# A change to a kernel

A Trainium2 kernel in raw Bass. Each change is traced through the code before it is run; then its result is given, and at the end why.

## The inputs

From the reference program:

~~~python
kernel_name = 'mk_perceiver_d1_seqx_r4_0f7a23'
~~~

The reference program's inputs, by name, type and shape:

~~~text
x: float32 [8, 64, 256]
ctx_1024: float32 [8, 1601, 256]
mask_BxSxS2_bf0: bool [8, 64, 1601]
L0_xattn_Wq: float32 [256, 256]
L0_xattn_bq: float32 [256]
L0_xattn_Wk: float32 [256, 256]
L0_xattn_bk: float32 [256]
L0_xattn_Wv: float32 [256, 256]
L0_xattn_bv: float32 [256]
L0_xattn_Wo: float32 [256, 256]
L0_xattn_bo: float32 [256]
L0_attn_Wq: float32 [16, 16, 256]
L0_attn_bq: float32 [16, 16]
L0_attn_Wk: float32 [16, 16, 256]
L0_attn_bk: float32 [16, 16]
L0_attn_Wv: float32 [16, 16, 256]
L0_attn_bv: float32 [16, 16]
L0_attn_Wo: float32 [256, 256]
L0_attn_bo: float32 [256]
L0_ffn_W_r: float32 [256, 256]
L0_ffn_W_k: float32 [256, 256]
L0_ffn_W_v: float32 [256, 256]
L0_ffn_mu_r: float32 [256]
L0_ffn_mu_k: float32 [256]
~~~

## The kernel

This version passes the check below. Parts that the changes do not touch are left out, as marked.

~~~python
import concourse.bass as bass
from concourse import mybir
from contextlib import ExitStack
F32 = mybir.dt.float32
F32R = mybir.dt.float32r
BF16 = mybir.dt.bfloat16
I32 = mybir.dt.int32
U8 = mybir.dt.uint8
ALU = mybir.AluOpType
ACT = mybir.ActivationFunctionType
AX = mybir.AxisListType
P = 128
C_ID, C_PAIR, C_HEAD, C_SIDE = 0, 128, 160, 168
CONSTS = 176
class Ring:
    def __init__(self, banks, filled, freed, per_batch=0):
        self.banks, self.filled, self.freed = banks, filled, freed
        self.n, self.turns = len(banks), per_batch // len(banks)
    def bank(self, u):
        return self.banks[u % self.n]
    def count(self, u, batch):
        return batch * self.turns + u // self.n if self.turns else u // self.n
    def wait_free(self, eng, u, batch=0):
        if u >= self.n:
            eng.wait_ge(self.freed[u % self.n], self.count(u, batch))
    def wait_filled(self, eng, u, batch=0):
        eng.wait_ge(self.filled[u % self.n], self.count(u, batch) + 1)
    def last_fills(self, us):
        last = {}
        for u in us:
            last[u % self.n] = u
        return [(n, u // self.n + 1) for n, u in last.items()]
    def wait_taken(self, eng, us, batch=0):
        for n, count in self.last_fills(us):
            eng.wait_ge(self.freed[n], batch * self.turns + count if self.turns else count)
def perceiver_layer(
    nc, x, ctx, mask, Wq, bq, Wk, bk, Wv, bv, Wo, bo,
    sWq, sbq, sWk, sbk, sWv, sbv, sWo, sbo, fWr, fWk, fWv, mu_r, mu_k, consts, out,
):
    B, LQ, D = x.shape
    LK = ctx.shape[1]
    H = 16
    DK = D // H
    DH = D // P
    G = H // 2
    PAIR = 2 * DK
    KT = -(-LK // P)
    KTAIL = LK - (KT - 1) * P
    KPAD = KT * P
    CH = 402
    NCH = 4
    KS = NCH * CH
    T = B * LQ
    TJ = T // P
    LAST = B - 1
    QSCALE = -1.0 / DK ** 0.5
    MASKED = 2.0 ** 60
    PADDED = 2.0 ** 100
    EPS = 1e-5
    RSQRT_SEED = 0x5F3759DF
    assert T % P == 0 and KS >= LK and CH % 2 == 0 and 2 * LQ == P
    PT_TILES = [range(0, 4), range(4, 7), range(7, 10), range(10, 13)]
    NV = NC = (KT + 1) // 2
    NK = DH * NCH
    SIDE = [
        [("V", 0), ("V", 1), ("V", 2)],
        [("V", 3), ("V", 4), ("V", 5)],
        [("V", 6), ("C", 0), ("C", 1), ("C", 2), ("C", 3)],
        [("C", 4), ("C", 5), ("C", 6)],
        [("K", 0), ("K", 1), ("K", 2)],
        [("K", 3), ("K", 4), ("K", 5)],
        [("K", 6), ("K", 7)],
        [],
    ]
    NW = 7
    SIDE_LAST = [
        SIDE[0],
        SIDE[1],
        [("V", 6), ("W", 0), ("W", 1), ("Y", 0)],
        [("W", 2), ("Y", 1)],
        [("W", 3), ("W", 4), ("X", 0), ("Y", 2)],
        [("W", 5), ("W", 6), ("X", 1)],
        [("X", 2), ("QK", 0)],
        [("QK", 1), ("QK", 2)],
    ]
    EARLY = TJ - 1
    def uses(side):
        order = []
        for g in range(G):
            order += [("PT", g, f) for f in range(len(PT_TILES))] + side[g]
        return {item: n for n, item in enumerate(order)}
    USE, USE_LAST = uses(SIDE), uses(SIDE_LAST)
    PER = len(USE)
    FIRST = [("X", 0), ("X", 1), ("Q", 0), ("Q", 1)] + [("C", n) for n in range(NC)] + [("K", n) for n in range(NK)]
    FUSE = {item: n for n, item in enumerate(FIRST)}
    BASE = len(FIRST)
    STAGES = ["Y", "X", "QK", "V", "S0", "S1", "T0", "T1", "O", "OT", "Y2", "X3", "F", "FV"]
    SKEW = [0, 1, 2, 2]
    TAIL = sorted(((n, j) for n in range(len(STAGES)) for j in range(TJ) if j >= EARLY or n >= 3),
                  key=lambda nj: (nj[0] + SKEW[nj[1]], nj[1]))
    TAIL = [(STAGES[n], j) for n, j in TAIL]
    TUSE = {item: n for n, item in enumerate(TAIL)}
    with ExitStack() as stack:
        def sb(name, shape, dt):
            return stack.enter_context(nc.sbuf_tensor(name, shape, dt))
        def sem(name):
            return stack.enter_context(nc.semaphore(name))
# ... lines 108 to 123 left out
        attnT = sb("attnT", [P, DH, T], F32)
        xres = sb("xres", [P, TJ, D], F32)
        cst = sb("cst", [P, CONSTS], F32)
        cols = sb("cols", [P, 2, DH], F32)
# ... lines 128 to 133 left out
        recipT = sb("recipT", [P, P], F32)
        prod = sb("prod", [P, 2, LQ], F32)
        stats = sb("stats", [P, TJ, 6], F32)
        mv = sb("mv", [P, TJ, 2], F32)
        rstd = sb("rstd", [P, TJ], F32)
        newton = sb("newton", [P, 5, TJ], F32)
        newton_bits = sb("newton_bits", [P, 1, TJ], I32)
        sbv_col = sb("sbv_col", [P, 3, DH], F32)
        sbo_row = sb("sbo_row", [P, D], F32)
# ... lines 143 to 145 left out
        head_mask = cst[:, C_HEAD:C_HEAD + H // DH]
# ... lines 147 to 152 left out
        def part(flat, at, *shape):
            size = 1
            for s in shape:
                size *= s
            v = flat[:, at:at + size]
            if len(shape) == 2:
                return v.rearrange("p (a b) -> p a b", b=shape[1])
            if len(shape) == 3:
                return v.rearrange("p (a b c) -> p a b c", b=shape[1], c=shape[2])
            return v.rearrange("p (a b c d) -> p a b c d", b=shape[1], c=shape[2], d=shape[3])
# ... lines 163 to 169 left out
        score_banks = stack.enter_context(nc.psum_tensor("score_banks", [P, NCH, 512], F32))
        ring_banks = [stack.enter_context(nc.psum_tensor(f"ring{n}", [P, 512], F32)) for n in range(3)]
        pv_bank = stack.enter_context(nc.psum_tensor("pv_bank", [P, 512], F32))
        q_dram = nc.dram_tensor("q_stacks", (B, 3 * PAIR, G, P), F32, kind="Internal").ap()
# ... lines 174 to 198 left out
        prod_ready = sem("prod_ready")
        pv_free = sem("pv_free")
        ring = Ring(ring_banks, [sem(f"filled{n}") for n in range(3)], [sem(f"freed{n}") for n in range(3)], PER)
        tail_banks = [score_banks[:, n, :] for n in range(NCH)] + [r[:, :] for r in ring_banks] + [pv_bank[:, :]]
        tring = Ring(tail_banks, [sem(f"tfilled{n}") for n in range(8)], [sem(f"tfreed{n}") for n in range(8)])
        assert PER % 3 == 0
        def use(item, last=False):
            return BASE + (USE_LAST if last else USE)[item]
        w_nat = part(flat_k, 0, NW, DH, D)
        wT6 = part(flat_c, 0, 6, DH, D)
        wT1 = sb("wT1", [P, DH, D], F32)
        def wT(n):
            return wT6[:, n] if n < 6 else wT1
        W_Q, W_K, W_V, W_O, W_FR, W_FK, W_FV = range(NW)
        HH = H // DH
        VW = DK + 1
        at_k = NW * DH * D
        xn2 = part(flat_k, at_k, TJ, D)
        xnT2 = part(flat_k, at_k + TJ * D, TJ, DH, P)
        q2T = part(flat_k, 0, TJ, DH, P)
        k2T = part(flat_k, TJ * D, TJ, DH, P)
        xrT = part(flat_k, 2 * TJ * D, TJ, DH, P)
        xkT = part(flat_p, TJ * 2 * D, TJ, DH, P)
        k2_diag = part(flat_pT, 0, 2 * DH * 2, HH, LQ)
        p2T = part(flat_pT, 2 * DH * 2 * HH * LQ, 2 * DH, 4, P)
        p2 = part(flat_p, 0, 2 * DH, HH, LQ)
        v2 = part(flat_v, 0, TJ * 2, G, 2 * VW)
        o2 = part(flat_v, TJ * 2 * G * 2 * VW, TJ, D)
        kaT, gate = xnT2, xn2
        xn2_ready = sem("xn2_ready")
        diag_ready = [sem("diag_ready0"), sem("diag_ready1")]
        ones_ready = sem("ones_ready")
        p2_ready = [sem("p2_ready0"), sem("p2_ready1")]
        xn3_ready = sem("xn3_ready")
        scaled_ready = sem("scaled_ready")
        relu_ready = sem("relu_ready")
        ka_ready = sem("ka_ready")
        sum_ready = sem("sum_ready")
        def wait_qk(eng, j):
            if j < EARLY:
                ring.wait_taken(eng, [use(("QK", j), True)], LAST)
            else:
                tring.wait_taken(eng, [TUSE["QK", j]])
        max2 = sb("max2", [P, TJ, DH, HH], F32)
        recip2 = sb("recip2", [P, TJ, H], F32)
        block = stack.enter_context(nc.Block())
        @block.sync
        def _(sp):
            sp.dma_start(xres[:, :, :], x.rearrange("(j b) q d -> (b q) j d", b=2)).then_inc(x_loaded, 16)
            sp.dma_start(cst[:, :], consts).then_inc(x_loaded, 16)
            def load_context(b):
                src = ctx[b] if type(b) is int else \
                    ctx.rearrange("b s d -> (b s d)")[bass.ds(b, LK * D)].rearrange("(s d) -> s d", d=D)
                sp.dma_start(context[:, 0:KT - 1, :],
                             src[0:(KT - 1) * P, :].rearrange("(t p) d -> p t d", p=P)).then_inc(context_loaded, 16)
                sp.dma_start(context[0:KTAIL, KT - 1, :], src[(KT - 1) * P:LK, :]).then_inc(context_loaded, 16)
            def load_mask(b):
                for h2 in range(2):
                    src = mask[b] if type(b) is int else \
                        mask.rearrange("b q s -> (b q s)")[bass.ds(b, LQ * LK)].rearrange("(q s) -> q s", s=LK)
                    sp.dma_start(mask_b[h2 * LQ:(h2 + 1) * LQ, :], src).then_inc(mask_loaded, 16)
            def load_q(b, second):
                lo = second * G // 2
                src = q_dram[b] if type(b) is int else \
                    q_dram.rearrange("b r g c -> (b r g c)")[bass.ds(b, 3 * PAIR * G * P)]\
                    .rearrange("(r g c) -> r g c", g=G, c=P)
                sp.dma_start(q_stack[:, lo:lo + G // 2, :].bitcast(F32), src[:, lo:lo + G // 2, :])\
                  .then_inc(q_second_loaded if second else q_first_loaded, 16)
            def stack_keys(half):
                for p in range(4):
                    g = 4 * half + p
                    for n, which in enumerate((0, 0, 1)):
                        sp.dma_start(k_stack[n * PAIR:(n + 1) * PAIR, g, :].bitcast(F32),
                                     keysT[p * PAIR:(p + 1) * PAIR, which, half, :])\
                          .then_inc(stacked[g], 16)
# ... lines 274 to 294 left out
            def body(b, more):
                def known(v):
                    return v if type(v) is int else sp.snap(v)
# ... lines 298 to 313 left out
                if more:
                    sp.wait_ge(ring.filled[use(("C", NC - 1)) % 3], transposed)
                    sp.nop(nofuse=True)
                    load_context(context_at)
# ... lines 318 to 333 left out
            for n, w in enumerate((sWq, sWk, sWv, sWo, fWr, fWk, fWv)):
                w = w.rearrange("h d e -> (h d) e") if len(w.shape) == 3 else w
                sp.dma_start(w_nat[:, n], w.rearrange("(t p) n -> p t n", p=P)).then_inc(tail_w_loaded, 16)
            out_t = out.rearrange("(j b) q d -> (b q) j d", b=2)
            for j in range(TJ):
                sp.wait_ge(sum_ready, j + 1)
                sp.dma_start(out_t[:, j, :], xres[:, j, :]).then_inc(out_stored, 16)
            sp.wait_ge(out_stored, 16 * TJ)
        @block.gpsimd
        def _(pool):
            for n, v in enumerate((bq, bk)):
                pool.dma_start(cols[:, n, :], v.rearrange("(t p) -> p t", p=P),
                               allow_slow_non_contiguous=True).then_inc(small_loaded, 16)
            for n in range(2):
                pool.dma_start(bv_row[:, n, :], bv.rearrange("(a n) -> a n", a=1).broadcast_to([P, D]))\
                    .then_inc(small_loaded, 16)
            pool.dma_start(bo_row[:, :], bo.rearrange("(a n) -> a n", a=1).broadcast_to([P, D])).then_inc(small_loaded, 16)
            pool.dma_start(wo[:, :, :], Wo.rearrange("(t p) n -> p t n", p=P)).then_inc(small_loaded, 16)
            for n, v in enumerate((sbq, sbk, sbv)):
                pool.dma_start(sbv_col[:, n, :], v.rearrange("h d -> (h d)").rearrange("(t p) -> p t", p=P),
                               allow_slow_non_contiguous=True)\
                    .then_inc(small_loaded, 16)
            pool.dma_start(sbo_row[:, :], sbo.rearrange("(a n) -> a n", a=1).broadcast_to([P, D]))\
                .then_inc(small_loaded, 16)
            for n, v in enumerate((mu_r, mu_k)):
                pool.dma_start(mus[:, n, 0, :], v.rearrange("(t p) -> p t", p=P),
                               allow_slow_non_contiguous=True).then_inc(small_loaded, 16)
            pool.memset(ctxT_hi[:, :, LK:KPAD].bitcast(F32), 0.0).then_inc(pads_ready, 1)
            pool.memset(ctxT_lo[:, :, LK:KPAD].bitcast(F32), 0.0).then_inc(pads_ready, 1)
            pool.memset(mask_add[:, LK:KS], PADDED).then_inc(pads_ready, 1)
            for j in range(TJ):
                if j == 0:
                    pool.wait_ge(pv_free, 2 * B + 1)
                wait_qk(pool, j)
                if j >= 2:
                    tring.wait_filled(pool, TUSE["S1", j - 2])
                for b2 in range(2):
                    nc.gpsimd.tensor_tensor(
                        k2_diag[:, (j % 2) * 4 + 2 + b2],
                        k2T[:, j, 1, b2 * LQ:(b2 + 1) * LQ].unsqueeze(1).broadcast_to([P, HH, LQ]),
                        head_mask.unsqueeze(2).broadcast_to([P, HH, LQ]), ALU.mult).then_inc(diag_ready[1], 1)
        SMALL = 16 * 12
        PADS = 3
        @block.scalar
        def _(act):
            def copy(dst, src):
                return nc.scalar.activation(dst, src, ACT.Copy)
            def context_hi(n, u, b):
                tiles = min(2, KT - 2 * n)
                width = P * tiles if n < NC - 1 else KTAIL
                ring.wait_filled(act, u, b)
                src = ring.bank(u)[:, :].rearrange("p (t k) -> p t k", t=DH)[:, :, 0:width]
                copy(ctxT_hi[:, :, 2 * n * P:2 * n * P + width], src).then_inc(hi_ready, 1)
            def keys_hi(n, u, b, first=False):
                half, c = divmod(n, NCH)
                ring.wait_filled(act, u, b)
                if c == 0 and not first:
                    for g in range(4 * half, 4 * half + 4):
                        act.wait_ge(stacked[g], (b + 1) * 48)
                nc.scalar.activation(keysT[:, 0, half, c * CH:(c + 1) * CH].bitcast(F32R), ring.bank(u)[:, 0:CH],
                                     ACT.Identity, bias=cols[:, 1, half:half + 1]).then_inc(hi_ready, 1)
            def exps(b, g):
                s = b * G + g
                act.wait_ge(masked_ready, s + 1)
                nc.scalar.activation(probs[:, g % 2, 0:KS], probs[:, g % 2, 0:KS], ACT.Exp,
                                     bias=xmin[:, g % 2:g % 2 + 1], scale=-1.0,
                                     accum_out=psums[:, g:g + 1]).then_inc(probs_ready, 1)
            def take_qk(j, bank, freed):
                for n, dst in enumerate((q2T, k2T)):
                    for half in range(DH):
                        at = (n * DH + half) * P
                        last = nc.scalar.activation(dst[:, j, half], bank[:, at:at + P], ACT.Identity,
                                                    bias=sbv_col[:, n, half:half + 1])
                last.then_inc(freed, 1)
# ... lines 408 to 416 left out
            def body(b, last):
                for g in range(G):
                    for f, tiles in enumerate(PT_TILES):
                        u = use(("PT", g, f), last)
                        ring.wait_filled(act, u, b)
                        bank = ring.bank(u)
                        done = copy(probsT[:, g % 4, tiles[0]:tiles[-1] + 1, :],
                                    bank[:, 0:len(tiles) * P].rearrange("p (t c) -> p t c", c=P))
                        if g % 4 == 3 and f == len(PT_TILES) - 1:
                            done = copy(recipT[:, :], bank[:, 3 * P:4 * P])
                        done.then_inc(ring.freed[u % 3], 1)
# ... lines 428 to 450 left out
            body(LAST, True)
            act.wait_ge(pv_free, 2 * B + 1)
            for stage, j in TAIL:
                u = TUSE[stage, j]
                if stage in ("Y", "O", "Y2", "FV"):
                    continue
                tring.wait_filled(act, u)
                bank, freed = tring.bank(u), tring.freed[u % tring.n]
                if stage == "X":
# ... lines 460 to 469 left out
                elif stage in ("S0", "S1"):
                    half = int(stage[1])
                    tring.wait_taken(act, [u])
                    rows = p2[:, (j % 2) * 2 + half]
                    nc.scalar.activation(rows, rows, ACT.Exp, scale=DK ** -0.5).then_inc(p2_ready[half], 1)
                elif stage in ("T0", "T1"):
                    if j >= 2:
                        tring.wait_filled(act, TUSE["O", j - 2])
                    copy(p2T[:, (j % 2) * 2 + int(stage[1])], bank[:, :].rearrange("p (g c) -> p g c", c=P))                        .then_inc(freed, 1)
                elif stage == "OT":
# ... lines 480 to 496 left out
        def _(dve):
            steps = [0]
            def link(ins):
                steps[0] += 1
                ins.then_inc(dve_step, 1)
                dve.wait_ge(dve_step, steps[0])
            def layernorm(tiles, dst, ready):
                j0, n = tiles[0], len(tiles)
                for j in tiles:
                    last = nc.vector.bn_stats(stats[:, j, :], xres[:, j, :])
                link(last)
                for j in tiles:
                    last = nc.vector.bn_aggr(mv[:, j, :], stats[:, j, :])
                link(last)
                v = [newton[:, i, 0:n] for i in range(3)]
                y, t, bits = newton[:, 3, 0:n], newton[:, 4, 0:n], newton_bits[:, 0, 0:n]
                link(nc.vector.tensor_scalar(v[0], mv[:, j0:j0 + n, 1], EPS, None, ALU.add))
                nc.vector.tensor_scalar(v[1], v[0], 0.25, None, ALU.mult)
                nc.vector.tensor_scalar(v[2], v[0], 0.0625, None, ALU.mult)
                link(nc.vector.tensor_scalar(bits, v[0].bitcast(I32), 1, None, ALU.logical_shift_right))
                link(nc.vector.tensor_scalar(y.bitcast(I32), bits, -1, RSQRT_SEED, ALU.mult, ALU.add))
                for i in range(3):
                    if n == 1:
                        link(nc.vector.scalar_tensor_tensor(out=t, in0=y, scalar=v[i], in1=y, op0=ALU.mult, op1=ALU.mult))
                    else:
                        link(nc.vector.tensor_tensor(t, y, y, ALU.mult))
                        link(nc.vector.tensor_tensor(t, t, v[i], ALU.mult))
                    link(nc.vector.scalar_tensor_tensor(out=y, in0=t, scalar=-3.0, in1=y, op0=ALU.add, op1=ALU.mult))
                link(nc.vector.tensor_scalar(rstd[:, j0:j0 + n], y, -0.125, None, ALU.mult))
                for j in tiles:
                    nc.vector.tensor_scalar(dst[:, j, :], xres[:, j, :], mv[:, j, 0:1], rstd[:, j:j + 1],
                                            ALU.subtract, ALU.mult).then_inc(ready, 1)
            def output_projected(j, bank, freed, wait_sum):
                nc.vector.tensor_tensor(xres[:, j, :], bank[:, 0:D], xres[:, j, :], ALU.add).then_inc(freed, 1)
                wait_sum()
                layernorm([j], xn2, xn2_ready)
                nc.vector.tensor_tensor(xres[:, j, :], xres[:, j, :], sbo_row[:, :], ALU.add)
            dve.wait_ge(x_loaded, 32)
            layernorm(range(TJ), xn, xn_ready)
            dve.wait_ge(w_loaded, 48)
            link(nc.vector.tensor_copy(wk_hi[:, :, :], w_raw[:, 1]))
            nc.vector.tensor_tensor(wk_lo[:, :, :], w_raw[:, 1], wk_hi[:, :, :], ALU.subtract).then_inc(weights_ready, 1)
            dve.wait_ge(small_loaded, SMALL)
            nc.vector.tensor_scalar(mus[:, :, 1, :], mus[:, :, 0, :], -1.0, 1.0, ALU.mult, ALU.add)
            for half in range(DH):
                u = FUSE["Q", half]
                ring.wait_filled(dve, u)
                nc.vector.tensor_scalar(qT[:, half, :], ring.bank(u)[:, :], cols[:, 0, half:half + 1], QSCALE,
                                        ALU.add, ALU.mult).then_inc(ring.freed[u % 3], 1)
            ring.wait_taken(dve, [FUSE["Q", half] for half in range(DH)])
            for h2 in range(2):
                for half in range(DH):
                    last = nc.vector.tensor_scalar(q_pair[:, half, :, h2, :],
                                                   qT[:, half, :].rearrange("p (b q) -> p b q", q=LQ),
                                                   side_mask[:, h2:h2 + 1], None, ALU.mult)
            link(last)
            flat = [v.rearrange("p a b c d -> p (a b c d)") for v in (q_pair, q_pair_hi, q_pair_lo)]
# ... lines 554 to 556 left out
            def make_mask(b):
                dve.wait_ge(mask_loaded, (b + 1) * 32)
                nc.vector.tensor_scalar(mask_add[:, 0:LK], mask_b[:, :], MASKED, None, ALU.mult).then_inc(mask_ready, 1)
                dve.wait_ge(mask_ready, b + 1)
            def context_lo(n, u, b, at):
                tiles = min(2, KT - 2 * n)
                width = P * tiles if n < NC - 1 else KTAIL
                dve.wait_ge(hi_ready, at)
                src = ring.bank(u)[:, :].rearrange("p (t k) -> p t k", t=DH)[:, :, 0:width]
                nc.vector.tensor_tensor(ctxT_lo[:, :, 2 * n * P:2 * n * P + width], src,
                                        ctxT_hi[:, :, 2 * n * P:2 * n * P + width], ALU.subtract)\
                    .then_inc(ring.freed[u % 3], 1)
            def keys_lo(n, u, b, at):
                half, c = divmod(n, NCH)
                dve.wait_ge(hi_ready, at)
                nc.vector.scalar_tensor_tensor(
                    out=keysT[:, 1, half, c * CH:(c + 1) * CH].bitcast(F32R), in0=ring.bank(u)[:, 0:CH],
                    scalar=cols[:, 1, half:half + 1], in1=keysT[:, 0, half, c * CH:(c + 1) * CH],
                    op0=ALU.add, op1=ALU.subtract).then_inc(ring.freed[u % 3], 1)
            def mask_scores(b, g):
                dve.wait_ge(scores_ready, b * G + g + 1)
                dve.nop(nofuse=True)
                nc.vector.tensor_tensor_reduce(
                    out=probs[:, g % 2, 0:KS].rearrange("p (n c) -> p n c", n=NCH),
                    in0=score_banks[:, :, 0:CH], in1=mask_add[:, :].rearrange("p (n c) -> p n c", n=NCH),
                    scale=1.0, scalar=3.0e38, op0=ALU.add, op1=ALU.min,
                    accum_out=xmin[:, g % 2:g % 2 + 1]).then_inc(masked_ready, 1)
            HI = NC + NK
# ... lines 585 to 588 left out
            for n in range(NK):
                keys_lo(n, FUSE["K", n], 0, NC + n + 1)
            for j in range(TJ):
                last = nc.vector.tensor_tensor(xres[:, j, :], xres[:, j, :], bo_row[:, :], ALU.add)
            link(last)
            nc.vector.memset(probs[:, :, KS:KPAD], 0.0).then_inc(pv_free, 1)
            dve.wait_ge(pv_free, 1)
            dve.wait_ge(pads_ready, PADS)
            make_mask(0)
            mask_scores(0, 0)
            def body(b, last):
                made = 0
                for g in range(G):
# ... lines 602 to 606 left out
                    for kind, n in (SIDE_LAST if last else SIDE)[g]:
                        u = use((kind, n), last)
                        if kind == "V":
                            ring.wait_filled(dve, u, b)
                            tiles = min(2, KT - 2 * n)
                            nc.vector.tensor_tensor(
                                values[:, 2 * n:2 * n + tiles, :],
                                ring.bank(u)[:, 0:tiles * D].rearrange("p (t d) -> p t d", d=D),
                                bv_row[:, 0:tiles, :], ALU.add).then_inc(ring.freed[u % 3], 1)
                        elif kind in "CK":
                            made += 1
                            (context_lo if kind == "C" else keys_lo)(n, u, b, (b + 1) * HI + made)
                        elif kind == "Y":
                            if n == 0:
                                dve.wait_ge(tail_w_loaded, 16 * NW)
                            ring.wait_filled(dve, u, b)
                            output_projected(n, ring.bank(u), ring.freed[u % 3], lambda: ring.wait_taken(dve, [u], b))
                    if g % 4 == 2:
                        h = 2 * b + g // 4
                        dve.wait_ge(probs_ready, b * G + g + 2)
                        nc.vector.reciprocal(precip[:, :], psums[:, g - 2:g + 2]).then_inc(recip_step, 1)
                        dve.wait_ge(recip_step, h + 1)
                        nc.vector.tensor_tensor(
                            pair_recip[:, :, :], precip[:, :].unsqueeze(2).broadcast_to([P, 4, PAIR]),
                            pair_mask.unsqueeze(1).broadcast_to([P, 4, PAIR]), ALU.mult).then_inc(pair_recip_ready, 1)
                    if g % 4 == 3:
                        h = 2 * b + g // 4
                        dve.wait_ge(pv_ready, h + 1)
                        nc.vector.tensor_tensor(prod[:, :, :].rearrange("p h q -> p (h q)"), pv_bank[:, 0:P],
                                                recipT[:, :], ALU.mult).then_inc(prod_ready, 1)
                        dve.wait_ge(prod_ready, h + 1)
                        at = b * LQ
                        dst = attnT[:, g // 4, at:at + LQ] if type(b) is int else attnT[:, g // 4, bass.ds(at, LQ)]
                        nc.vector.tensor_tensor(dst, prod[:, 0, :], prod[:, 1, :], ALU.add).then_inc(pv_free, 1)
            with dve.Fori(0, LAST) as b:
                body(b, False)
            body(LAST, True)
            ones = v2.rearrange("p b g (h d) -> p (b g) h d", h=2)[:, :, :, DK]
            nc.vector.tensor_copy(ones, pair_mask.rearrange("p (h d) -> p h d", h=2)[:, :, 0].unsqueeze(1)
                                  .broadcast_to([P, TJ * 2 * G, 2])).then_inc(ones_ready, 1)
            for stage, j in TAIL:
                if stage in ("X", "QK", "T0", "T1", "OT", "F"):
                    continue
                u = TUSE[stage, j]
                if stage != "V":
                    tring.wait_filled(dve, u)
                bank, freed = tring.bank(u), tring.freed[u % tring.n]
                if stage == "Y":
                    output_projected(j, bank, freed, lambda: tring.wait_taken(dve, [u]))
                elif stage == "V":
                    wait_qk(dve, j)
                    if j >= 2:
                        tring.wait_filled(dve, TUSE["S0", j - 2])
                    for b2 in range(2):
                        nc.vector.tensor_tensor(
                            k2_diag[:, (j % 2) * 4 + b2],
                            k2T[:, j, 0, b2 * LQ:(b2 + 1) * LQ].unsqueeze(1).broadcast_to([P, HH, LQ]),
                            head_mask.unsqueeze(2).broadcast_to([P, HH, LQ]), ALU.mult).then_inc(diag_ready[0], 1)
                elif stage in ("S0", "S1"):
                    half = int(stage[1])
                    s = bank[:, :].rearrange("p (h k) -> p h k", k=LQ)
                    link(nc.vector.tensor_reduce(max2[:, j, half, :], s, AX.X, ALU.max))
                    if j >= 2:
                        tring.wait_filled(dve, TUSE["T0" if half == 0 else "T1", j - 2])
                    nc.vector.tensor_tensor(p2[:, (j % 2) * 2 + half], s,
                                            max2[:, j, half, :].unsqueeze(2).broadcast_to([P, HH, LQ]),
                                            ALU.subtract).then_inc(freed, 1)
                elif stage == "O":
                    o = bank[:, 0:G * 2 * VW].rearrange("p (h d) -> p h d", d=VW)
                    link(nc.vector.reciprocal(recip2[:, j, :], o[:, :, DK]))
                    nc.vector.tensor_tensor(o2[:, j].rearrange("p (h d) -> p h d", d=DK), o[:, :, 0:DK],
                                            recip2[:, j, :].unsqueeze(2).broadcast_to([P, H, DK]), ALU.mult).then_inc(freed, 1)
                elif stage == "Y2":
                    nc.vector.tensor_tensor(xres[:, j, :], bank[:, 0:D], xres[:, j, :], ALU.add).then_inc(freed, 1)
                    tring.wait_taken(dve, [u])
                    layernorm([j], xn2, xn3_ready)
                elif stage == "X3":
                    dve.wait_ge(scaled_ready, j + 1)
                    for n, dst in ((0, xrT), (1, xkT)):
                        for half in range(DH):
                            mixed = dst[:, j, half].rearrange("p (b q) -> p b q", q=LQ)[:, :, 1:LQ]
                            before = bank[:, half * P:(half + 1) * P].rearrange("p (b q) -> p b q", q=LQ)[:, :, 0:LQ - 1]
                            last = nc.vector.scalar_tensor_tensor(
                                out=mixed, in0=before, scalar=mus[:, n, 1, half:half + 1], in1=mixed,
                                op0=ALU.mult, op1=ALU.add)
                    last.then_inc(freed, 1)
                elif stage == "FV":
                    tring.wait_taken(dve, [TUSE["F", j]])
                    nc.vector.scalar_tensor_tensor(out=gate[:, j], in0=gate[:, j], scalar=1.0, in1=bank[:, 0:D],
                                                   op0=ALU.add, op1=ALU.mult).then_inc(freed, 1)
                    tring.wait_taken(dve, [u])
                    nc.vector.scalar_tensor_tensor(out=xres[:, j, :], in0=gate[:, j], scalar=0.5, in1=xres[:, j, :],
                                                   op0=ALU.mult, op1=ALU.add).then_inc(sum_ready, 1)
        @block.tensor
        def _(pe):
            def transposes(dst, srcs):
                for n, src in enumerate(srcs):
                    rows, width = src.shape[0], src.shape[1]
                    last = nc.tensor.transpose(dst[0:width, n * P:n * P + rows], src, ident[0:rows, 0:rows])
                return last
            def accumulate(dst, terms):
                for n, (a, c) in enumerate(terms):
                    last = nc.tensor.matmul(dst, a, c, start=(n == 0), stop=(n == len(terms) - 1))
                return last
            def three_passes(dst, terms):
                terms = [t for ah, al, bh, bl in terms for t in ((ah, bh), (al, bh), (ah, bl))]
                for n, (a, c) in enumerate(terms):
                    last = nc.tensor.matmul(dst, a, c, start=(n == 0), stop=(n == len(terms) - 1))
                return last
            def context_transposes(n, u, b, wait):
                ring.wait_free(pe, u, b)
                if n == 0:
                    pe.wait_ge(context_loaded, wait)
                bank = ring.bank(u)
                for half in range(DH):
                    for t in range(2 * n, min(2 * n + 2, KT)):
                        rows = P if t < KT - 1 else KTAIL
                        at = half * 2 * P + (t - 2 * n) * P
                        last = nc.tensor.transpose(bank[:, at:at + rows],
                                                   context[0:rows, t, half * P:(half + 1) * P], ident[0:rows, 0:rows])
                last.then_inc(ring.filled[u % 3], 1)
            def project_keys(n, u, b, first):
                half, c = divmod(n, NCH)
                ring.wait_free(pe, u, b)
                cs = slice(half * P, (half + 1) * P)
                ks = slice(c * CH, (c + 1) * CH)
                three_passes(ring.bank(u)[:, 0:CH],
                             [(wk_hi[:, t, cs], wk_lo[:, t, cs], ctxT_hi[:, t, ks], ctxT_lo[:, t, ks])
                              for t in range(DH)]).then_inc(ring.filled[u % 3], 1)
            def project_values(n, u, b):
                ring.wait_free(pe, u, b)
                for i, t in enumerate(range(2 * n, min(2 * n + 2, KT))):
                    ks = slice(t * P, (t + 1) * P)
                    last = three_passes(ring.bank(u)[:, i * D:(i + 1) * D],
                                        [(ctxT_hi[:, d, ks], ctxT_lo[:, d, ks], wv_hi[:, d, :], wv_lo[:, d, :])
                                         for d in range(DH)])
                last.then_inc(ring.filled[u % 3], 1)
            def project_output(j, bank, w):
                return accumulate(bank[:, 0:D], [(attnT[:, t, j * P:(j + 1) * P], w[:, t, :]) for t in range(DH)])
            def transpose_tokens(j, bank):
                return transposes(bank, [xn2[:, j, half * P:(half + 1) * P] for half in range(DH)])
            def project_qk(j, bank):
                for n, w in enumerate((W_Q, W_K)):
                    for half in range(DH):
                        at = (n * DH + half) * P
                        last = accumulate(bank[:, at:at + P], [(wT(w)[:, t, half * P:(half + 1) * P], xnT2[:, j, t])
                                                               for t in range(DH)])
                return last
            def scores(b, g):
                if type(b) is not int or b * G + g > 0:
                    pe.wait_ge(masked_ready, b * G + g)
                if g % 4 == 0:
                    pe.wait_ge(q_second_loaded if g else q_first_loaded, (b + 1) * 16)
                pe.wait_ge(stacked[g], (b + 1) * 48)
                for c in range(NCH):
                    last = nc.tensor.matmul(score_banks[:, c, 0:CH], q_stack[:, g, :],
                                            k_stack[:, g, c * CH:(c + 1) * CH], start=True, stop=True)
                last.then_inc(scores_ready, 1)
            for half in range(DH):
                u = FUSE["X", half]
                pe.wait_ge(xn_ready, TJ)
                transposes(ring.bank(u), [xn[:, j, half * P:(half + 1) * P] for j in range(TJ)])\
                    .then_inc(ring.filled[u % 3], 1)
# ... lines 770 to 787 left out
            def body(b, last_batch):
                for g in range(G):
# ... lines 790 to 802 left out
                    for kind, n in (SIDE_LAST if last_batch else SIDE)[g]:
# ... lines 804 to 821 left out
                        elif kind == "X":
                            ring.wait_free(pe, u, b)
                            pe.wait_ge(xn2_ready, n + 1)
                            transpose_tokens(n, ring.bank(u)).then_inc(ring.filled[u % 3], 1)
                        elif kind == "QK":
                            ring.wait_taken(pe, [use((k, m), True) for k, m in (("X", n), ("W", NW - 1))], b)
                            ring.wait_free(pe, u, b)
                            project_qk(n, ring.bank(u)).then_inc(ring.filled[u % 3], 1)
                        else:
                            if n == 0:
                                ring.wait_taken(pe, [use(("C", m)) for m in range(NC)], b)
                            project_keys(n, u, b, False)
                    if g % 4 == 3:
                        need = [use(("PT", i, f), last_batch) for i in range(g - 3, g + 1) for f in range(len(PT_TILES))]
                        if g == 3:
                            need = [use(("V", n), last_batch) for n in range(NV)] + need
                        pe.wait_ge(pv_free, 2 * b + g // 4 + 1)
                        ring.wait_taken(pe, need, b)
                        for t in range(KT):
# ... lines 841 to 848 left out
            body(LAST, True)
            ring.wait_taken(pe, [use(("PT", G - 1, f), True) for f in range(len(PT_TILES))] + [use(("QK", EARLY - 1), True)], LAST)
            pe.wait_ge(masked_ready, B * G)
            pe.wait_ge(pv_free, 2 * B + 1)
            for stage, j in TAIL:
                u = TUSE[stage, j]
                tring.wait_free(pe, u)
                bank = tring.bank(u)
                if stage == "Y":
                    last = project_output(j, bank, wo)
                elif stage == "X":
                    pe.wait_ge(xn2_ready, j + 1)
                    last = transpose_tokens(j, bank)
                elif stage == "QK":
                    tring.wait_taken(pe, [TUSE["X", j]])
                    last = project_qk(j, bank)
                elif stage == "V":
                    for b2 in range(2):
                        for t in range(DH):
                            for h2 in range(2):
                                last = nc.tensor.matmul(bank[h2 * LQ:(h2 + 1) * LQ, b2 * D:(b2 + 1) * D],
                                                        xnT2[:, j, t, b2 * LQ:(b2 + 1) * LQ], wT(W_V)[:, t, :],
                                                        start=(t == 0), stop=(t == DH - 1), skip_group_check=True)
                elif stage in ("S0", "S1"):
                    half = int(stage[1])
                    wait_qk(pe, j)
                    pe.wait_ge(diag_ready[half], 2 * j + 2)
                    for b2 in range(2):
                        last = nc.tensor.matmul(bank[b2 * LQ:(b2 + 1) * LQ, :], q2T[:, j, half, b2 * LQ:(b2 + 1) * LQ],
                                                k2_diag[:, (j % 2) * 4 + half * 2 + b2].rearrange("p h k -> p (h k)"),
                                                start=True, stop=True)
                elif stage in ("T0", "T1"):
                    half = int(stage[1])
                    pe.wait_ge(p2_ready[half], j + 1)
                    flat = p2[:, (j % 2) * 2 + half].rearrange("p h k -> p (h k)")
                    last = transposes(bank, [flat[:, i * P:(i + 1) * P] for i in range(4)])
                elif stage == "O":
                    tring.wait_taken(pe, [TUSE[s, j] for s in ("V", "T0", "T1")])
                    if j == 0:
                        pe.wait_ge(ones_ready, 1)
                    for g in range(G):
                        for b2 in range(2):
                            last = nc.tensor.matmul(bank[b2 * LQ:(b2 + 1) * LQ, g * 2 * VW:(g + 1) * 2 * VW],
                                                    p2T[:, (j % 2) * 2 + g // 4, g % 4, b2 * LQ:(b2 + 1) * LQ],
                                                    v2[:, 2 * j + b2, g, :], start=True, stop=True, skip_group_check=True)
                elif stage == "OT":
                    tring.wait_taken(pe, [TUSE["O", j]])
                    last = transposes(bank, [o2[:, j, half * P:(half + 1) * P] for half in range(DH)])
                elif stage == "Y2":
                    tring.wait_taken(pe, [TUSE["OT", j]])
                    last = project_output(j, bank, wT(W_O))
                elif stage == "X3":
                    pe.wait_ge(xn3_ready, j + 1)
                    last = transpose_tokens(j, bank)
                elif stage == "F":
                    tring.wait_taken(pe, [TUSE["X3", j]])
                    for half in range(DH):
                        accumulate(bank[:, half * P:(half + 1) * P],
                                   [(wT(W_FK)[:, t, half * P:(half + 1) * P], xkT[:, j, t]) for t in range(DH)])
                    last = accumulate(bank[:, D:2 * D], [(xrT[:, j, t], wT(W_FR)[:, t, :]) for t in range(DH)])
                else:
                    pe.wait_ge(ka_ready, j + 1)
                    last = accumulate(bank[:, 0:D], [(kaT[:, j, t], wT(W_FV)[:, t, :]) for t in range(DH)])
                last.then_inc(tring.filled[u % tring.n], 1)
_INS = ["x", "ctx_1024", "mask_BxSxS2_bf0",
        "L0_xattn_Wq", "L0_xattn_bq", "L0_xattn_Wk", "L0_xattn_bk", "L0_xattn_Wv", "L0_xattn_bv",
# ... lines 915 to 918 left out
def shape_constants(np):
    c = np.zeros((P, CONSTS), np.float32)
    row = np.arange(P)
    c[:, C_ID:C_ID + P] = np.eye(P, dtype=np.float32)
    c[:, C_PAIR:C_PAIR + 32] = (row[:, None] // 64) == (np.arange(32)[None, :] // 16)
    c[:, C_HEAD:C_HEAD + 8] = (row[:, None] // 16) == np.arange(8)[None, :]
    c[:, C_SIDE:C_SIDE + 2] = (row[:, None] // 16) % 2 == np.arange(2)[None, :]
    return c
def kernel(**inputs):
# ... lines 928 to 933 left out
    for name in _INS:
        a = _np.ascontiguousarray(inputs[name])
        arrays[f"in_{name}_dram"] = a
        args.append(nc.dram_tensor(f"in_{name}_dram", a.shape, _mybir.dt.from_np(a.dtype), kind="ExternalInput").ap())
    a = shape_constants(_np)
    arrays["in_consts_dram"] = a
    args.append(nc.dram_tensor("in_consts_dram", a.shape, _mybir.dt.from_np(a.dtype), kind="ExternalInput").ap())
    args.append(nc.dram_tensor("out_0_dram", (8, 64, 256), _mybir.dt.float32, kind="ExternalOutput").ap())
# ... lines 942 to 945 left out
~~~

## The check

Each version is built for the chip and then run in the instruction-level simulator with its race detector on. The run must end, and the outputs must be finite and agree with the reference within bounds. A version can fail by a data race, a semaphore race, a deadlock, NaN or inf, wrong values, a read of memory that it has not written, or a refusal by the build. The simulator fills memory that was never written with NaN and refuses most reads of bytes that still belong to an earlier tile. The race detector takes semaphore waits and drains, with what follows from them, as order. Queue order serves between TensorE's matmuls and transposes, except in the row-tile case below; on another engine it does not order a compute instruction's write after an earlier compute instruction's read, whatever the distance. It also counts as data races, when nothing orders them, two engines on one PSUM bank and 32-partition quadrant, reads included; two matmuls from different row tiles of one tiling mode into one bank and quadrant; and two Pool instructions in which different Q7 cores both read or both write the same 16 partitions, the cores being counted from each operand's start partition. A wait on an engine's compute instruction covers its earlier compute instructions. Most reads of SBUF or PSUM bytes last written under another tensor's name are refused, padding included.

## Change 1, to the kernel above

~~~diff
--- before.py
+++ after.py
@@ -76,13 +76,14 @@
     SIDE_LAST = [
         SIDE[0],
         SIDE[1],
-        [("V", 6), ("W", 0), ("W", 1), ("Y", 0)],
-        [("W", 2), ("Y", 1)],
-        [("W", 3), ("W", 4), ("X", 0), ("Y", 2)],
-        [("W", 5), ("W", 6), ("X", 1)],
+        [("V", 6), ("W", 0), ("W", 1)],
+        [("Y", 0), ("Y", 1), ("Y", 2), ("W", 2)],
+        [("W", 3), ("W", 4), ("W", 5)],
+        [("W", 6), ("X", 0), ("X", 1)],
         [("X", 2), ("QK", 0)],
         [("QK", 1), ("QK", 2)],
     ]
+    DIAG_BY_VECTOR = 2
     EARLY = TJ - 1
     def uses(side):
         order = []
@@ -228,6 +229,7 @@
         xn2_ready = sem("xn2_ready")
         diag_ready = [sem("diag_ready0"), sem("diag_ready1")]
         ones_ready = sem("ones_ready")
+        bias_added = sem("bias_added")
         p2_ready = [sem("p2_ready0"), sem("p2_ready1")]
         xn3_ready = sem("xn3_ready")
         scaled_ready = sem("scaled_ready")
@@ -361,17 +363,26 @@
             pool.memset(ctxT_hi[:, :, LK:KPAD].bitcast(F32), 0.0).then_inc(pads_ready, 1)
             pool.memset(ctxT_lo[:, :, LK:KPAD].bitcast(F32), 0.0).then_inc(pads_ready, 1)
             pool.memset(mask_add[:, LK:KS], PADDED).then_inc(pads_ready, 1)
+            def add_bias(j):
+                pool.wait_ge(xn2_ready, j + 1)
+                nc.gpsimd.tensor_tensor(xres[:, j, :], xres[:, j, :], sbo_row[:, :], ALU.add).then_inc(bias_added, 1)
+            for j in range(EARLY):
+                add_bias(j)
+            pool.wait_ge(pv_free, 2 * B + 1)
             for j in range(TJ):
-                if j == 0:
-                    pool.wait_ge(pv_free, 2 * B + 1)
-                wait_qk(pool, j)
-                if j >= 2:
-                    tring.wait_filled(pool, TUSE["S1", j - 2])
-                for b2 in range(2):
-                    nc.gpsimd.tensor_tensor(
-                        k2_diag[:, (j % 2) * 4 + 2 + b2],
-                        k2T[:, j, 1, b2 * LQ:(b2 + 1) * LQ].unsqueeze(1).broadcast_to([P, HH, LQ]),
-                        head_mask.unsqueeze(2).broadcast_to([P, HH, LQ]), ALU.mult).then_inc(diag_ready[1], 1)
+                for half in range(DH):
+                    if half == 0 and j < DIAG_BY_VECTOR:
+                        continue
+                    wait_qk(pool, j)
+                    if j >= 2:
+                        tring.wait_filled(pool, TUSE[("S0", "S1")[half], j - 2])
+                    for b2 in range(2):
+                        nc.gpsimd.tensor_tensor(
+                            k2_diag[:, (j % 2) * 4 + half * 2 + b2],
+                            k2T[:, j, half, b2 * LQ:(b2 + 1) * LQ].unsqueeze(1).broadcast_to([P, HH, LQ]),
+                            head_mask.unsqueeze(2).broadcast_to([P, HH, LQ]), ALU.mult).then_inc(diag_ready[half], 1)
+                if j == 1:
+                    add_bias(TJ - 1)
         SMALL = 16 * 12
         PADS = 3
         @block.scalar
@@ -526,11 +537,8 @@
                 for j in tiles:
                     nc.vector.tensor_scalar(dst[:, j, :], xres[:, j, :], mv[:, j, 0:1], rstd[:, j:j + 1],
                                             ALU.subtract, ALU.mult).then_inc(ready, 1)
-            def output_projected(j, bank, freed, wait_sum):
+            def add_projection(j, bank, freed):
                 nc.vector.tensor_tensor(xres[:, j, :], bank[:, 0:D], xres[:, j, :], ALU.add).then_inc(freed, 1)
-                wait_sum()
-                layernorm([j], xn2, xn2_ready)
-                nc.vector.tensor_tensor(xres[:, j, :], xres[:, j, :], sbo_row[:, :], ALU.add)
             dve.wait_ge(x_loaded, 32)
             layernorm(range(TJ), xn, xn_ready)
             dve.wait_ge(w_loaded, 48)
@@ -620,7 +628,10 @@
                             if n == 0:
                                 dve.wait_ge(tail_w_loaded, 16 * NW)
                             ring.wait_filled(dve, u, b)
-                            output_projected(n, ring.bank(u), ring.freed[u % 3], lambda: ring.wait_taken(dve, [u], b))
+                            add_projection(n, ring.bank(u), ring.freed[u % 3])
+                            if n == EARLY - 1:
+                                ring.wait_taken(dve, [use(("Y", j), last) for j in range(EARLY)], b)
+                                layernorm(range(EARLY), xn2, xn2_ready)
                     if g % 4 == 2:
                         h = 2 * b + g // 4
                         dve.wait_ge(probs_ready, b * G + g + 2)
@@ -652,8 +663,12 @@
                     tring.wait_filled(dve, u)
                 bank, freed = tring.bank(u), tring.freed[u % tring.n]
                 if stage == "Y":
-                    output_projected(j, bank, freed, lambda: tring.wait_taken(dve, [u]))
+                    add_projection(j, bank, freed)
+                    tring.wait_taken(dve, [u])
+                    layernorm([j], xn2, xn2_ready)
                 elif stage == "V":
+                    if j >= DIAG_BY_VECTOR:
+                        continue
                     wait_qk(dve, j)
                     if j >= 2:
                         tring.wait_filled(dve, TUSE["S0", j - 2])
@@ -677,7 +692,8 @@
                     nc.vector.tensor_tensor(o2[:, j].rearrange("p (h d) -> p h d", d=DK), o[:, :, 0:DK],
                                             recip2[:, j, :].unsqueeze(2).broadcast_to([P, H, DK]), ALU.mult).then_inc(freed, 1)
                 elif stage == "Y2":
-                    nc.vector.tensor_tensor(xres[:, j, :], bank[:, 0:D], xres[:, j, :], ALU.add).then_inc(freed, 1)
+                    dve.wait_ge(bias_added, j + 1)
+                    add_projection(j, bank, freed)
                     tring.wait_taken(dve, [u])
                     layernorm([j], xn2, xn3_ready)
                 elif stage == "X3":
~~~

### Trace

1. Hunks in order.
 - `SIDE_LAST`: moves `("Y", 0..2)` to g = 3, `X0`, `X1` to g = 5 and the W items between g = 3 and g = 5; it touches ring slots and `filled`/`freed` counts in the last batch. `DIAG_BY_VECTOR = 2` is new.
 - New semaphore `bias_added`.
 - Pool: `add_bias` on `xres` and `sbo_row`; Pool now also makes the half 0 diagonals for j = 2, 3, touching `k2_diag`, `k2T` and `diag_ready[0]`.
 - DVE: `output_projected` becomes `add_projection`; the bias add leaves DVE.
 - DVE body: one `layernorm(range(EARLY), xn2, xn2_ready)` after Y2.
 - DVE tail: Y spelled out; V returns early for j >= 2.
 - DVE Y2: waits for `bias_added`.

2. Ring numbering. Shapes give B = 8, T = 512, TJ = 4, EARLY = 3, DH = 2, BASE = 2 + 2 + 7 + 8 = 19. The last batch still holds 32 PT items and 23 side items. Positions: V6 18, W0 19, W1 20, Y0..Y2 25..27, W2 28, W3..W5 33..35, W6 40, X0 41, X1 42, X2 47, QK0 48, QK1 53, QK2 54. Does `last_fills` drop something by keeping the last entry of a bank? For `[X n, W 6]`: W6 is u = 59, bank 2; X0 60, bank 0; X1 61, bank 1; X2 66, bank 0. No X shares W6's bank, so both waits survive. The DVE wait on Y0..Y2 uses u = 44, 45, 46, banks 2, 0, 1, within-batch counts 15, 16, 16: one wait per bank.

3. Do the moved Y items find their data? Y2 reads `attnT` columns of batches 4 and 5. PE passed `pe.wait_ge(pv_free, 2 * b + g // 4 + 1)` with b = 6, g = 7, value 14, while batch 5 ends at 13. That is ordered. The PE lines that handle Y and W in `body` are left out and stay unjudged. X0 at g = 5 waits `xn2_ready` 1, which DVE gives at g = 3, so no cycle appears there.

4. `layernorm(range(EARLY), ...)`, n = 3, takes the two-op branch `tensor_tensor(t, y, y)` then `tensor_tensor(t, t, v[i])`, each inside `link`. Its first `link(last)` after `bn_stats` waits for the newest DVE instruction, which covers earlier ones, so writes to `mv`, `newton` and `rstd` come after older reads. Its `xres` reads follow the three-bank wait of step 2. `xn2` lies in the `flat_k` bytes past `w_nat`; DVE still waits `tail_w_loaded` at Y0. `xn2_ready` rises 1, 2, 3 in tile order and reaches 4 in the tail.

5. `add_bias(j)`. Pool waits `xn2_ready >= j + 1`; that increment sits on the last DVE read of `xres[:, j]` before the Y2 stage. Is `sbo_row` landed for Pool, which has no `small_loaded` wait of its own? DVE waited `small_loaded` at 192 (12 DMAs of 16) before any `xn2_ready`, so the order carries over. All operands are SBUF, starting at partition 0, so each Q7 core keeps its own 16 partitions; nothing touches PSUM, which the Trainium skill bars to GpSimd on its PSUM page. The next access, DVE's Y2, waits `bias_added` j + 1, and Pool adds in order 0, 1, 2, 3. Closed by `dve.wait_ge(bias_added, j + 1)`.

6. Could Pool hang? `add_bias(3)` sits after j = 1 and needs `xn2_ready` 4, from the tail's Y3. Y3 has sort key (0 + 2, 3), the first TAIL item, and needs nothing from Pool. DVE's Y2 for j = 3 comes far later. No cycle.

7. Half 0 diagonals. The TAIL order near the start, by keys, is Y3; V0, X3; S0_0, V1, QK3; S1_0, S0_1, V2, V3; and so on. DVE makes half 0 for j = 0 and 1 in stage V, two instructions each with `.then_inc(diag_ready[0], 1)`. Pool makes j = 2 and 3 with `.then_inc(diag_ready[half], 1)`, half = 0. PE waits `pe.wait_ge(diag_ready[half], 2 * j + 2)`: 2, 4, 6, 8. So one semaphore now has two incrementing engines. Is Pool's j = 2 pair ordered after DVE's j = 1 pair?

8. Pool's waits before that pair: `pv_free` 17; `wait_qk` for j = 0 and 1; `xn2_ready` 4 inside `add_bias(3)`; `wait_qk(pool, 2)`, which is a `ring` wait on QK2 of the last batch; `tring.wait_filled(pool, TUSE["S0", 0])`. The fill of S0_0 follows PE's wait for `diag_ready[0] >= 2`, hence DVE's V0. The `xn2_ready` 4 increment precedes V0 on DVE. Nothing named reaches V1. DVE's order is Y3, V0, S0_0, V1: DVE itself waits for S0_0 filled, then runs a 512-element reduce with its `link` and a 512-element subtract, and only then V1.

9. By hand: after V0 the semaphore is 2. PE fills S0_0. Pool and DVE are both released. Pool goes directly to its two multiplies for j = 2 (`k2_diag` rows 0 and 1); DVE has two PSUM operations before V1's rows 4 and 5. Pool may take the semaphore to 3 and 4 first. PE at S0_1 waits `diag_ready[0] >= 2 * 1 + 2 = 4`. That value can be two from V0 plus two from Pool, with V1's rows unwritten; or two from V0 plus two from V1; or one from each side. Could another PE wait before S0_1 force V1? PE meets V1 (reads `xnT2` and `wT(W_V)`), QK3 (waits X3 taken) and S1_0 (waits `diag_ready[1] >= 2`, from Pool). The `tring.wait_free` waits cannot do it either: S0_1 is the eighth TAIL item (Y3 0, V0 1, X3 2, S0_0 3, V1 4, QK3 5, S1_0 6, S0_1 7), so every fill so far has u < 8 and waits for nothing. Then `wait_qk(pe, 1)` is a ring wait. The suspicion stands.

10. Consequence: the wait at 4 can be met by different increments, with no order between the DVE and Pool increments of `diag_ready[0]`. Behind it, PE's read of `k2_diag` row 4 can precede DVE's write, which would also be a data race on that row. The half 1 side has only Pool increments, and its slot reuse waits on S1 of j - 2; nothing changes there.

11. Slot reuse of half 0: Pool's j = 2 rows 0 and 1 replace DVE's j = 0 rows after S0_0 filled, so PE's read is finished; for j = 3 it is S0_1 filled. These are sound in themselves, but S0_1 inherits the faulty wait.

12. Weighing: ring moves, `add_bias`, the joint layernorm and Y2 close. The one fault is `diag_ready[0]` shared by two unordered engines. Unordered increments toward PE's wait at 4 exist on any schedule; the misread of row 4 follows only if Pool's increments win. The detector is therefore expected to complain of the semaphore first, with the data race on `k2_diag` the next likeliest wording.

Verdict before the run: it fails with a semaphore race (chance of passing: 4 in 100).

### Result

The version failed with a semaphore race.

~~~text
SemaphoreRace: PE (I-2663) waits for semaphore $157 diag_ready0 >= 4, which can be met by Pool (I-319) (incremented it to 3), Pool (I-320) (incremented it to 4) and also by DVE (I-1223) (incremented it to 5), DVE (I-1224) (incremented it to 6): on hardware the wait may pass after either.
~~~

## Trying a fix

Steps 7 to 10 found this: PE (I-2663) is the `2 * j + 2` wait for `diag_ready0 >= 4` at j = 1; Pool's I-319 and I-320 and DVE's I-1223 and I-1224 are the unordered pairs. Pool has to start its pair after DVE's four increments.

~~~diff
--- before.py
+++ after.py
@@ -384,4 +384,5 @@
                 if j == 1:
                     add_bias(TJ - 1)
+                    pool.wait_ge(diag_ready[0], 2 * DIAG_BY_VECTOR)
         SMALL = 16 * 12
         PADS = 3
~~~

Before Pool's first half 0 increment only DVE's four exist, so the new wait at 4 counts exactly those, and Pool's come after them. PE's waits at 2 and 4 then count only DVE's, those at 6 and 8 add Pool's. The new risk is a cycle, but DVE's V1 needs S0_0 filled and the ring's QK1, neither of which waits for Pool's j = 2 pair. A fault hidden in the left-out ring lines remains possible. Chance of passing: 91 in 100.

The patched version passed the check.

The run confirms that the added wait removes the semaphore race and brings no deadlock in the simulator; the patched version was not run on a chip. The patch cures the fault. It gives up Pool's freedom to write rows 0 and 1 for j = 2 before V1 has written rows 4 and 5, an order the data do not need. A second semaphore for Pool's half 0 pairs, with PE's counts to match, is another place to mend.

## Why change 1 failed

The deciding rule concerns a wait for at least a count: an increment that the wait does not count, but that could meet it in place of one that it counts, must be ordered after the wait, or after the increments that it does count. PE's wait at 4 means to count DVE's four increments, and Pool's pair for j = 2 was ordered neither after that wait nor after V1's pair. The message names these two pairs. Before the change each of the two semaphores had one incrementing engine: DVE for `diag_ready[0]`, Pool for `diag_ready[1]`.

A chip could be harmed too: the overview page of the Trainium skill says that engines synchronize only through semaphores, and the count lets PE read unwritten rows.

The trace in hindsight. The trace's verdict was right; steps 8 and 9 decided it. Step 1 is false in a detail: "moves `("Y", 0..2)` to g = 3, `X0`, `X1` to g = 5". Y1 already stood at g = 3 and X1 at g = 5; only Y0, Y2 and X0 change group there, and among the W items only W5 does. Nothing later rests on it. Step 3 left the PE lines for Y and W unjudged because they are left out. The pass of the patched version, which keeps the new `SIDE_LAST`, `add_bias` and the joint layernorm, settles those doubts for the simulator. The data race on `k2_diag` that step 10 adds was not reported; with the added wait PE's wait at 4 covers V1's writes, so it is closed as well.

To carry over. When a change splits the producers of a buffer between two engines, check whether both now increment one semaphore. If they do, each increment that a consumer's wait does not count, but that could meet it in place of one that it counts, has to be ordered after that wait or after the increments that it counts; a total that adds up does not by itself say whose work is done.
